# A change to a kernel

A Trainium2 kernel in raw Bass. Each change is traced through the code before it is run; then its result is given, and at the end why.

## The inputs

From the reference program:

~~~python
kernel_name = 'mk_gnn_ffn_d2_gnn_r32_11a4a8'
~~~

The reference program's inputs, by name, type and shape:

~~~text
x: float32 [256, 512]
src: int32 [8448]
dst: int32 [8448]
edge_type_4: int32 [8448]
edge_weight: float32 [8448]
L0_gnn_W: float32 [512, 512]
L0_gnn_b: float32 [512]
L0_gnn_diffusion_weights: float32 [4]
L0_ffn_ln1_g: float32 [512]
L0_ffn_ln1_b: float32 [512]
L0_ffn_Wq: float32 [512, 512]
L0_ffn_bq: float32 [512]
L0_ffn_Wk: float32 [512, 512]
L0_ffn_bk: float32 [512]
L0_ffn_Wv: float32 [512, 512]
L0_ffn_bv: float32 [512]
L0_ffn_Wo: float32 [512, 512]
L0_ffn_bo: float32 [512]
L0_ffn_gate_W: float32 [512, 8]
L0_ffn_gate_b: float32 [8]
L0_ffn_W1: float32 [8, 512, 2048]
L0_ffn_b1: float32 [8, 2048]
L0_ffn_W2: float32 [8, 2048, 512]
L0_ffn_b2: float32 [8, 512]
L1_gnn_W_self: float32 [512, 512]
L1_gnn_b_self: float32 [512]
L1_gnn_W_rel: float32 [4, 512, 512]
L1_gnn_b_rel: float32 [4, 512]
L1_gnn_ln1_g: float32 [512]
L1_gnn_ln1_b: float32 [512]
L1_gnn_ln2_g: float32 [512]
L1_gnn_ln2_b: float32 [512]
L1_gnn_W_ffn1: float32 [512, 1024]
L1_gnn_b_ffn1: float32 [1024]
L1_gnn_W_ffn2: float32 [1024, 512]
L1_gnn_b_ffn2: float32 [512]
L1_ffn_W: float32 [7, 160, 160]
L1_ffn_b: float32 [7, 160]
~~~

## The kernel

This version passes the check below. Parts that the changes do not touch are left out, as marked.

~~~python
from contextlib import ExitStack
import numpy as np
import concourse.bass as bass
from concourse import mybir
ALU = mybir.AluOpType
ACT = mybir.ActivationFunctionType
F32 = mybir.dt.float32
BF16 = mybir.dt.bfloat16
F16 = mybir.dt.float16
I32 = mybir.dt.int32
AX_X = mybir.AxisListType.X
ds = bass.ds
P = 128
N = 256
D = 512
NT = N // P
KD = D // P
H, HD = 8, 64
NE, FF = 8, 2048
NF = FF // P
R = 4
F2 = 2 * D
NF2 = F2 // P
# ... lines 24 to 26 left out
NG = CH // GC
GX = NE - 2
GPE = 3
EARLY = NG - GX * GPE
WD = 32
NW = N // WD
UNROLL = 11
# ... lines 34 to 39 stand in the diff
ROUND = 12582912.0
SLOT = 4096
V_BQ, V_BK, V_BF1, V_GA, V_GB = 0, 4, 8, 16, 22
NV = 28
# ... lines 44 to 47 left out
def build(nc, a):
    with ExitStack() as ctx:
        def sb(name, shape, dt=F32):
            return ctx.enter_context(nc.sbuf_tensor(name, shape, dt))
        def sem(name):
            return ctx.enter_context(nc.semaphore(name))
        ps = ctx.enter_context(nc.psum_tensor("ps", [P, 8, 512], F32))
# ... lines 55 to 57 left out
        xn = sb("xn", [P, NT, D])
        xnT = sb("xnT", [P, KD, N])
        rel = sb("rel", [P, NT, N * R])
        iota = sb("iota", [P, N * R], F16)
        ident = sb("ident", [P, P])
# ... lines 63 to 67 left out
        vec = sb("vec", [P, NV])
# ... lines 69 to 98 left out
        feat = sb("feat", [P, 2, NT, 3])
# ... lines 100 to 102 left out
        def view(base, at, shape, dt=None):
# ... lines 104 to 110 left out
        KW = KD * D
        W0, Wq, Wk, Wv, Wo = (view(pre, i * KW, (KD, D)) for i in range(5))
        s6, s7 = ring[:, 6, :], ring[:, 7, :]
        qT, kT, vR, oR = (view(s6, i * 1024, sh) for i, sh in enumerate(((KD, N), (KD, N), (NT, D), (NT, D))))
        oT = xnT
        B, S, A, M1, Q = (view(s7, i * 512, (NT, N)) for i in range(5))
# ... lines 117 to 121 left out
        sortT = view(pre, NF * N, (KD, 2 * N))
# ... lines 123 to 139 left out
        Wf1 = view(ring[:, 3, :], 0, (KD, F2))
        Wf2 = view(ring[:, 4, :], 0, (NF2, D))
        GWA = view(ring[:, 5, :], 0, (GL, GE))
        GWB = view(ring[:, 5, :], GL * GE, (GL, GE))
        GW0 = ring[0:3, 5, 2 * GL * GE:2 * GL * GE + GE]
        UT = view(pre, 0, (KD, R, N))
        hT = view(pre, NF * N, (NF2, N))
        ghA = pre[:, NF * N + NF2 * N:NF * N + NF2 * N + 4 * N].rearrange("p (l q n) -> p l q n", l=2, q=2)
        ghB = pre[:, NF * N + NF2 * N + 4 * N:NF * N + NF2 * N + 8 * N].rearrange("p (l q n) -> p l q n", l=2, q=2)
        h0T = pre[0:3, NF * N + NF2 * N + 8 * N:NF * N + NF2 * N + 10 * N]
        outrow = view(pre, NF * N, (NT, D))
        x_in, edge_in, w0_in, small_in, rows_in, gate_in = map(sem, ("x_in", "edge_in", "w0_in", "small_in", "rows_in", "gate_in"))
        qkvo_in = [sem(f"w{c}_in") for c in "qkvo"]
# ... lines 153 to 155 left out
        wrel_in, wself_in, wf1_in, wf2_in, gw_in, rowsb_in = map(
# ... lines 157 to 160 left out
        dve_step = sem("dve_step")
# ... lines 162 to 164 left out
        b_ready, bt_done, a_ready, m1_done, m1_ready, m2_done, q2_ready, h_out, h_row, h_scaled, l0_done = map(sem, (
            "b_ready", "bt_done", "a_ready", "m1_done", "m1_ready", "m2_done", "q2_ready", "h_out", "h_row", "h_scaled",
            "l0_done"))
        sum0, mean0, sq0, rstd0 = map(sem, ("sum0", "mean0", "sq0", "rstd0"))
        xn0_ready, xt0_done, xt0_ready = map(sem, ("xn0_ready", "xt0_done", "xt0_ready"))
# ... lines 170 to 182 stand in the diff
            sem, ("o_done", "gate_done", "gate_max", "gate_exp", "route_ready", "cum_done", "cnt_ready", "perm_ready"))
        sort_done, sort_ready, permt_done, permt_ready = map(sem, ("sort_done", "sort_ready", "permt_done", "permt_ready"))
        srcoh_built, relrhs_built, win_done, win_added = map(
            sem, ("srcoh_built", "relrhs_built", "win_done", "win_added"))
        dstf_ready = sem("dstf_ready")
        dstt_done, span_ready, spant_done, win_ready = map(sem, ("dstt_done", "span_ready", "spant_done", "win_ready"))
        group_built, group_done, group_added = map(sem, ("group_built", "group_done", "group_added"))
        deg_done, rel_ready = sem("deg_done"), sem("rel_ready")
        h_done, hid_ready, e2_done, outs_ready = map(sem, ("h_done", "hid_ready", "e2_done", "outs_ready"))
        outst_done, rows_ready, rows_ready_act, l0ffn_done = map(sem, ("outst_done", "rows_ready", "rows_ready_act", "l0ffn_done"))
# ... lines 193 to 201 stand in the diff
        def by_width(eng, n, run):
            with eng.If(n < WIDTHS[0] + 1):
                run(WIDTHS[0])
# ... lines 205 to 208 left out
        def _(sp):
# ... lines 210 to 212 left out
            for n, w in enumerate((Wq, Wk, Wv, Wo)):
                sp.dma_start(w, a["Wqkvo"][n].rearrange("(k p) n -> p k n", p=P)).then_inc(qkvo_in[n], 16)
# ... lines 215 to 225 left out
            sp.wait_ge(ort_done, 2)
            load_slot(0, 6)
            sp.wait_ge(group_done, EARLY)
# ... lines 229 to 247 left out
            sp.dma_start(Wf1, a["W_f1"].rearrange("(k p) n -> p k n", p=P)).then_inc(wf1_in, 16)
# ... lines 249 to 251 left out
            sp.dma_start(GWA, a["GW"].rearrange("l p n -> p l n")).then_inc(gw_in, 16)
            sp.dma_start(GWB, a["GWB"].rearrange("l p n -> p l n")).then_inc(gw_in, 16)
            sp.dma_start(GW0, a["GW0"]).then_inc(gw_in, 16)
# ... lines 255 to 259 left out
        def _(pool):
# ... lines 261 to 267 left out
            nc.gpsimd.tensor_scalar(ln0[:, 1, :], ln0[:, 4, :], 1.0 / D, EPS, ALU.mult, ALU.add).then_inc(pool_step, 1)
# ... lines 269 to 273 left out
            nc.gpsimd.memset(ident[:], 0.0).then_inc(pool_step, 1)
# ... lines 275 to 288 left out
            for t in range(NT):
                nc.gpsimd.memset(rel[:, t, :], 0.0).then_inc(group_added, 1)
# ... lines 291 to 295 left out
            for n in range(NT * 6):
                if n == NT:
                    pool.wait_ge(k_done, 1)
                    nc.gpsimd.memset(sortT[:, :, N:2 * N], 0.0).then_inc(zeroed, 1)
# ... lines 300 to 304 left out
                nc.gpsimd.tensor_scalar(vpe[:, t:t + 1], mv[:, t, 1:2], EPS, None, ALU.add).then_inc(pool_step, 1)
# ... lines 306 to 309 left out
        def _(act):
            act.dma_start(x[:], a["x"].rearrange("(t p) d -> p t d", p=P)).then_inc(x_in, 16)
            act.dma_start(vec[:], a["vec"]).then_inc(small_in, 16)
# ... lines 313 to 317 left out
            for t in range(NT):
                ins = nc.scalar.activation(xn[:, t, :], x[:, t, :], ACT.Identity, accum_out=ln0[:, 3, t:t + 1])
# ... lines 320 to 322 left out
            for t in range(NT):
                ins = nc.scalar.activation(xn[:, t, :], x[:, t, :], ACT.Square, bias=ln0[:, 0, t:t + 1],
# ... lines 325 to 328 left out
            for t in range(NT):
                ins = nc.scalar.activation(xn[:, t, :], x[:, t, :], ACT.Identity, bias=ln0[:, 5, t:t + 1],
# ... lines 331 to 333 left out
            nc.scalar.activation(xnT[:], ps[:, 2:4, :].rearrange("p b (k n) -> p (b k) n", k=2), ACT.Copy).then_inc(xt0_ready, 1)
            act.wait_ge(rows_in, 32)
            for t in range(NT):
                act.wait_ge(h_out, t + 1)
                nc.scalar.activation(hR[:, t, :], ps[:, 4 + t, :], ACT.Copy).then_inc(h_row, 1)
# ... lines 339 to 352 stand in the diff
                act.wait_ge(neg_max, h + 1)
                if h >= 3:
                    act.wait_ge(probt_done, h - 2)
                for t in range(NT):
                    ins = nc.scalar.activation(prob[:, h % 3, t, :], ps[:, h % 3, t * N:(t + 1) * N], ACT.Exp,
                                               bias=sm[:, h % 3, t:t + 1], accum_out=attsum[:, t, h:h + 1])
                ins.then_inc(exp_done, 1)
            exponentials(0)
            exponentials(1)
            for h in range(H):
                if h % 2 == 0:
                    act.wait_ge(probt_done, h + 1)
                    if h >= 2:
                        act.wait_ge(av_done, h - 1)
                    nc.scalar.activation(probT[:, 0], ps[:, 3, :].rearrange("p (u n) -> p u n", u=NT), ACT.Copy)\
# ... lines 368 to 376 stand in the diff
                                           accum_out=sm[:, 6, t:t + 1])
            ins.then_inc(gate_exp, 1)
            nc.scalar.activation(tables[:, 0:1], nhalf[:, 0:1], ACT.Gelu_apprx_tanh)
            act.wait_ge(sort_done, 1)
            nc.scalar.activation(sortT[:, 2:4, 0:N], ps[:, 3, :].rearrange("p (k n) -> p k n", k=2), ACT.Copy)\
                .then_inc(sort_ready_act, 1)
            act.wait_ge(cnt_ready, 1)
            with act.Fori(0, NE // 2) as i:
                for s in range(2):
                    e = 2 * i + s
                    n = act.value_load(cnt[0:1, ds(NE + e, 1)], min_val=0, max_val=N)
                    def gelus(w):
                        act.wait_ge(ebias_in[s], 16 * i + 16)
                        act.wait_ge(e2_done, e + 1)
                        for f in range(NF):
                            act.wait_ge(h_done, e * NF + f + 1)
                            nc.scalar.activation(hidT[:, f, 0:w], ps[:, f % HB, 0:w], ACT.Gelu_apprx_tanh,
                                                 bias=ebias[:, s, f:f + 1]).then_inc(hid_ready, 1)
                    by_width(act, n, gelus)
# ... lines 396 to 412 stand in the diff
            def adj_chunk(c, s, **flags):
                pe.wait_ge(adj_built, c + 1)
# ... lines 415 to 428 stand in the diff
            def project(t):
                for k in range(KD):
                    mm(ps[:, 4 + t, :], xnT[:, k, t * P:(t + 1) * P], W0[:, k, :], start=k == 0, stop=False)
                mm(ps[:, 4 + t, :], ones[0:1, :], b0row, start=False, stop=True).then_inc(h_out, 1)
# ... lines 433 to 437 left out
            for k in range(KD):
                for t in range(NT):
                    at = (k % 2) * N + t * P
                    ins = nc.tensor.transpose(ps[:, 2 + k // 2, at:at + P], xn[:, t, k * P:(k + 1) * P], ident[:])
# ... lines 442 to 450 left out
            for t in range(NT):
                for u in range(NT):
                    ins = nc.tensor.transpose(ps[:, 6, t * N + u * P:t * N + (u + 1) * P], B[:, u, t * P:(t + 1) * P], ident[:])
            ins.then_inc(bt_done, 1)
            project(1)
            for src, bank, ready, done in ((S, 7, a_ready, m1_done), (M1, 6, m1_ready, m2_done)):
                pe.wait_ge(ready, 1)
                for t in range(NT):
                    for m in range(NT):
                        ins = mm(ps[:, bank, t * N:(t + 1) * N], A[:, m, t * P:(t + 1) * P], src[:, m, :],
                                 start=m == 0, stop=m == NT - 1)
                ins.then_inc(done, 1)
            pe.wait_ge(h_row, NT)
            pe.wait_ge(q2_ready, 1)
            for t in range(NT):
                for k in range(NT):
                    ins = mm(ps[:, 2 + t, :], Q[:, k, t * P:(t + 1) * P], hR[:, k, :], start=k == 0, stop=k == NT - 1)
# ... lines 468 to 482 stand in the diff
                    for m in range(2):
                        ins = nc.tensor.transpose(ps[0:1, 7, m * CH:(m + 1) * CH], span[:, m:m + 1], ident[0:CH, 0:CH])
                    ins.then_inc(spant_done, 1)
            def values(t):
                for k in range(KD):
                    ins = mm(ps[:, 6 + t, :], xnT[:, k, t * P:(t + 1) * P], Wv[:, k, :], start=k == 0, stop=k == KD - 1)
                ins.then_inc(v_done, 1)
            def scores(h):
                p0, j = HD * (h % 2), h // 2
                if h >= 3:
                    pe.wait_ge(exp_done, h - 2)
                for t in range(NT):
                    ins = mm(ps[:, h % 3, t * N:(t + 1) * N], qT[p0:p0 + HD, j, t * P:(t + 1) * P], kT[p0:p0 + HD, j, :],
                             start=True, stop=True)
                ins.then_inc(score_done, 1)
            def weighted(h):
                pe.wait_ge(probt_ready[h % 2], h // 2 + 1)
                for t in range(NT):
                    for u in range(NT):
                        ins = mm(ps[:, 6 + t, h * HD:(h + 1) * HD], probT[:, h % 2, u, t * P:(t + 1) * P],
                                 vR[:, u, h * HD:(h + 1) * HD], start=u == 0, stop=u == NT - 1)
                ins.then_inc(av_done, 1)
            pe.wait_ge(qkvo_in[2], 16)
# ... lines 506 to 512 left out
            for h in range(H):
                if h + 2 < H:
                    scores(h + 2)
                pe.wait_ge(exp_done, h + 1)
                if h >= 2:
                    pe.wait_ge(probt_ready[h % 2], h // 2)
                for t in range(NT):
                    for u in range(NT):
                        ins = nc.tensor.transpose(ps[:, 3 + h % 2, u * N + t * P:u * N + (t + 1) * P],
                                                  prob[:, h % 3, t, u * P:(u + 1) * P], ident[:])
                ins.then_inc(probt_done, 1)
                if h == 1:
                    pe.wait_ge(v_ready, 1)
# ... lines 526 to 540 stand in the diff
                        ins = mm(out[:, t * WD * R:(t + 1) * WD * R], sources[:, c, t * P:(t + 1) * P],
                                 weights[:, c, :], start=c == 0, stop=c == GC - 1)
                return ins
            def early_group(g):
# ... lines 545 to 557 stand in the diff
            ins.then_inc(gate_done, 1)
            for g in range(EARLY // 2, EARLY):
                early_group(g)
            pe.wait_ge(route_ready, 1)
            for t in range(NT):
                for u in range(t + 1):
                    mm(ps[:, 5, t * NE:(t + 1) * NE], (trib if u == t else onesb)[:], picks[:, u, 1, :], start=u == 0, stop=False)
                for u in range(NT):
                    mm(ps[:, 5, t * NE:(t + 1) * NE], onesb[:], picks[:, u, 0, :], start=False, stop=u == NT - 1)
            for u in range(NT):
                ins = mm(ps[:, 5, NT * NE:(NT + 2) * NE], onesb[:], picks[:, u].rearrange("p a e -> p (a e)"),
# ... lines 569 to 571 left out
            for j in range(KD):
                for k in range(NT):
                    ins = mm(ps[:, 2 + j // 2, (j % 2) * N:(j % 2 + 1) * N], xn[:, k, j * P:(j + 1) * P], perm[:, k, :],
# ... lines 575 to 577 left out
            ins.then_inc(sort_done, 1)
            pe.wait_ge(sort_ready, 1)
# ... lines 580 to 646 left out
            def back():
                pe.wait_ge(rel_ready, 1)
                for t in range(NT):
                    for u in range(NT):
                        ins = nc.tensor.transpose(ps[:, HB, u * N + t * P:u * N + (t + 1) * P], perm[:, t, u * P:(u + 1) * P],
                                                  ident[:])
# ... lines 653 to 656 left out
            for u in range(NT):
                for j in range(KD):
                    ins = nc.tensor.transpose(ps[:, u, j * P:(j + 1) * P], outsT[:, j, u * P:(u + 1) * P], ident[:])
# ... lines 660 to 662 left out
            for t in range(NT):
                for u in range(NT):
                    if t == 0 and u == 1:
# ... lines 666 to 683 stand in the diff
                for k in range(KD):
                    mm(ps[:, 2 + t, :], xnT[:, k, t * P:(t + 1) * P], Wself[:, k, :], start=False, stop=False)
            pe.wait_ge(wrel_in, 16)
            pe.wait_ge(ut_ready, 2 * KD)
            for t in range(NT):
                for r in range(R):
# ... lines 690 to 741 stand in the diff
            steps = [0]
            def link(ins):
# ... lines 744 to 747 left out
            def measure(src, t):
                link(V.bn_stats(stats[:, t, :], src[:, t, :]))
                norms[0] += 1
                V.bn_aggr(mv[:, t, :], stats[:, t, :]).then_inc(ln_var, 1)
            def normalise(src, t, width=D):
                measure(src, t)
                dve.wait_ge(ln_rstd, norms[0])
                return V.tensor_scalar(xn[:, t, 0:width], src[:, t, 0:width], mv[:, t, 0:1], rstd[:, t:t + 1], ALU.subtract, ALU.mult)
            def normalise_affine(out, t, gain, shift):
                measure(xn, t)
                dve.wait_ge(ln_var, norms[0])
# ... lines 759 to 767 stand in the diff
            dve.wait_ge(dstf_ready, 1)
            link(V.tensor_copy(key[:], edge_i[:, 2, :]))
            link(V.scalar_tensor_tensor(key[:], dstf[:], float(R), key[:], ALU.mult, ALU.add))
# ... lines 771 to 790 left out
            link(V.tensor_reduce(sm[:, 8, :], S, AX_X, ALU.add))
# ... lines 792 to 801 left out
            link(V.scalar_tensor_tensor(Q, M1, misc[:, M_DW + 2:M_DW + 3], Q, ALU.mult, ALU.add))
            dve.wait_ge(m2_done, 1)
            V.scalar_tensor_tensor(Q, ps[:, 6, :].rearrange("p (t n) -> p t n", t=NT), misc[:, M_DW + 3:M_DW + 4], Q,
                                   ALU.mult, ALU.add).then_inc(q2_ready, 1)
            dve.wait_ge(x_in, 16)
            for t in range(NT):
                dve.wait_ge(h_scaled, t + 1)
                dve.wait_ge(l0_done, t + 1)
# ... lines 810 to 816 stand in the diff
            dve.wait_ge(xn_ready, NT)
            dve.wait_ge(xt_done, 2)
            link(V.tensor_tensor(xn[:], xn[:], rowsA[:, RA_BO, :].unsqueeze(1).broadcast_to([P, NT, D]), ALU.add))
# ... lines 820 to 826 stand in the diff
            for m, op in enumerate((ALU.min, ALU.max)):
                link(V.tensor_reduce(winf[:, m, :], ps[0:1, 7, m * CH:(m + 1) * CH].rearrange("p (g c) -> p g c", c=GC), AX_X, op))
# ... lines 829 to 831 left out
            V.tensor_scalar(win[:, 0:NG], winf[:, 0, :], float(R), None, ALU.mult)
# ... lines 833 to 838 left out
            def weights(out, first, col):
                for c in range(GC):
                    ins = V.tensor_scalar(out[:, c, :], iota[:, ds(col, WD * R)], key[:, ds(first + c, 1)],
                                          edge_w[:, ds(first + c, 1)], ALU.is_equal, ALU.mult)
                return ins
            def add_window(bank, col, at=0):
                part = rel[:, :, ds(col, WD * R)]
                return V.tensor_tensor(part, ps[:, bank, at:at + NT * WD * R].rearrange("p (t n) -> p t n", t=NT), part, ALU.add)
# ... lines 847 to 852 left out
            def row_max(h):
                dve.wait_ge(score_done, h + 1)
                link(V.tensor_reduce(sm[:, 4, :], ps[:, h % 3, :].rearrange("p (t n) -> p t n", t=NT), AX_X, ALU.max))
                V.tensor_scalar(sm[:, h % 3, :], sm[:, 4, :], -1.0, None, ALU.mult).then_inc(neg_max, 1)
                dve.wait_ge(neg_max, h + 1)
# ... lines 858 to 860 left out
            V.tensor_tensor(vR, ps[:, 6:8, :], rowsA[:, RA_BV, :].unsqueeze(1).broadcast_to([P, NT, D]), ALU.add).then_inc(v_ready, 1)
            for h in range(H):
                if h + 2 < H:
                    row_max(h + 2)
                if h % 2 == 1:
                    dve.wait_ge(probt_done, h + 1)
                    if h >= 2:
                        dve.wait_ge(av_done, h - 1)
                    V.tensor_copy(probT[:, 1], ps[:, 4, :].rearrange("p (u n) -> p u n", u=NT)).then_inc(probt_ready[1], 1)
            dve.wait_ge(exp_done, H)
            link(V.reciprocal(attsum[:], attsum[:]))
            dve.wait_ge(av_done, H)
# ... lines 873 to 884 stand in the diff
            link(V.tensor_reduce(sm[:, 4, :], g8[:, 0], AX_X, ALU.max))
            V.tensor_scalar(sm[:, 5, :], sm[:, 4, :], -1.0, None, ALU.mult).then_inc(gate_max, 1)
# ... lines 887 to 903 left out
            link(V.tensor_reduce(sm[:, 9, :], g8[:, 3], AX_X, ALU.add))
            for t in range(NT):
                ins = V.tensor_scalar(perm[:, t, :], iota[:, 0:N], sm[:, 9, t:t + 1], None, ALU.is_equal)
            ins.then_inc(perm_ready, 1)
            for g in range(EARLY):
# ... lines 909 to 915 stand in the diff
                    n, b = EARLY + e * GPE + m, (s * GPE + m) % 2
                    sources(srcoh[b], n * GC)
                    weights(relrhs[b], n * GC, window(n)).then_inc(group_built, 1)
                def add(m):
                    n, b = EARLY + e * GPE + m, (s * GPE + m) % 2
# ... lines 921 to 924 left out
                if groups:
                    build(0)
                    for m in range(1, GPE):
                        build(m)
                        add(m - 1)
                    add(GPE - 1)
# ... lines 931 to 962 left out
            with dve.If(wide > 0):
                dve.wait_ge(group_added, NG + NT)
                V.memset(rel[:], 0.0).then_inc(rel_cleared, 1)
                dve.wait_ge(rel_cleared, 1)
                with dve.Fori(0, NG) as g:
                    sources(srcoh[0], g * GC).then_inc(srcoh_built, 1)
                    with dve.Fori(0, NW) as w:
                        weights(relrhs[0], g * GC, w * (WD * R)).then_inc(relrhs_built, 1)
                        dve.wait_ge(win_done, g * NW + w + 1)
                        add_window(HB, w * (WD * R)).then_inc(win_added, 1)
# ... lines 973 to 981 left out
            V.tensor_copy(sorted_rows[:, 0, :], ps[:, 0, :]).then_inc(rows_ready, 1)
            for t in range(NT):
# ... lines 984 to 990 stand in the diff
                V.tensor_copy(UT[:, f, :, c * P:(c + 1) * P], ps[:, 4 + n % 4, :].rearrange("p (d r) -> p r d", r=R))\
                    .then_inc(ut_ready, 1)
            dve.wait_ge(rowsb_in, 32)
            for t in range(NT):
                dve.wait_ge(h1_done, t + 1)
# ... lines 996 to 1002 stand in the diff
            link(V.tensor_tensor(x[:], x[:], rowsB[:, RB_B2, :].unsqueeze(1).broadcast_to([P, NT, D]), ALU.add))
            for t in range(NT):
                dve.wait_ge(f2_done, t + 1)
                link(V.tensor_tensor(xn[:, t, :], ps[:, 2 + t, :], xn[:, t, :], ALU.add))
                link(normalise_affine(x, t, rowsB[:, RB_G2, :], x[:, t, :]))
                link(normalise(x, t, P))
                link(V.scalar_tensor_tensor(nib[:, t], xn[:, t, 64:128].rearrange("p (a b) -> p a b", a=4), 0.5,
# ... lines 1010 to 1012 left out
                link(V.tensor_scalar(nib[:, t, :, 1], nibm[:, t], -1.0, 16.0, ALU.mult, ALU.add))
                for q in range(2):
# ... lines 1015 to 1035 stand in the diff
            link(V.tensor_scalar(res[:], res[:], 15.0, None, ALU.min))
            for q in range(2):
                for t in range(NT):
                    link(V.tensor_scalar(oh16[:, q * NT + t, :], iota[:, 0:16], res[:, q, t:t + 1], m2[:, t:t + 1],
                                         ALU.is_equal, ALU.mult))
            for q in range(2):
                for t in range(NT):
                    o = outrow[:, t, P + 16 * q:P + 16 * (q + 1)]
                    ins = V.tensor_tensor(o, o, oh16[:, q * NT + t, :], ALU.add)
            ins.then_inc(out_ready, 1)
def kernel(**inputs):
# ... lines 1047 to 1052 left out
    def columns(v):
        return v.reshape(-1, P).T
# ... lines 1055 to 1094 left out
~~~

## The check

Each version is built for the chip and then run in the instruction-level simulator with its race detector on. The run must end, and the outputs must be finite and agree with the reference within bounds. A version can fail by a data race, a semaphore race, a deadlock, NaN or inf, wrong values, a read of memory that it has not written, or a refusal by the build. The simulator fills memory that was never written with NaN and refuses most reads of bytes that still belong to an earlier tile.

## Change 1, to the kernel above

~~~diff
--- before.py
+++ after.py
@@ -34,6 +34,7 @@
 WIDTHS = (128, 256)
 GE, GL = 160, 7
 GA, GB = P, GE - P
+LAG = 3
 OPCODE = 27
 RESULT = 2
 EPS = 1e-5
@@ -170,13 +171,11 @@
         zeroed = sem("zeroed")
         rel_cleared = sem("rel_cleared")
         xn_ready = sem("xn_ready")
-        xt_done = sem("xt_done")
-        xt_ready, xt_ready_act = sem("xt_ready"), sem("xt_ready_act")
+        xt_done, xt_ready = sem("xt_done"), sem("xt_ready")
         q_done, k_done, v_done = sem("q_done"), sem("k_done"), sem("v_done")
         q_ready, k_ready, v_ready = sem("q_ready"), sem("k_ready"), sem("v_ready")
-        score_done, neg_max, exp_done, probt_done, av_done, or_ready, ort_done, ot_ready, ot_ready_act = map(
-            sem, ("score_done", "neg_max", "exp_done", "probt_done", "av_done", "or_ready", "ort_done", "ot_ready",
-                  "ot_ready_act"))
+        score_done, neg_max, exp_done, probt_done, av_done, or_ready, ort_done, ot_ready = map(
+            sem, ("score_done", "neg_max", "exp_done", "probt_done", "av_done", "or_ready", "ort_done", "ot_ready"))
         probt_ready = [sem("probt_even_ready"), sem("probt_odd_ready")]
         sort_ready_act = sem("sort_ready_act")
         o_done, gate_done, gate_max, gate_exp, route_ready, cum_done, cnt_ready, perm_ready = map(
@@ -193,9 +192,8 @@
         u_done, ut_ready, h1_done = sem("u_done"), sem("ut_ready"), sem("h1_done")
         f1_done, f1_ready, f2_done = sem("f1_done"), sem("f1_ready"), sem("f2_done")
         feat_ready, feat_done, h0_ready = sem("feat_ready"), sem("feat_done"), sem("h0_ready")
-        ga_done = [sem(f"ga{q}_done") for q in range(2)]
-        gact_ready = [sem(f"gact{q}_ready") for q in range(2)]
-        gdve_ready = [sem(f"gdve{q}_ready") for q in range(2)]
+        layer_done = [sem(f"layer_tile{t}_done") for t in range(NT)]
+        units_ready = [sem(f"units_tile{t}_ready") for t in range(NT)]
         g_done = sem("g_done")
         out_ready = sem("out_ready")
         HB = 2
@@ -339,14 +337,15 @@
                 act.wait_ge(h_row, t + 1)
                 nc.scalar.activation(xn[:, t, :], hR[:, t, :], ACT.Copy, scale=misc[:, M_DW:M_DW + 1]).then_inc(h_scaled, 1)
             act.wait_ge(small_in, 48)
-            def columns(bank, n):
-                act.wait_ge(xt_done, 2 * n + 2)
-                nc.scalar.activation(xnT[:, 2:4, :], ps[:, bank + 1, :].rearrange("p (k n) -> p k n", k=2), ACT.Copy)\
-                    .then_inc(xt_ready_act, 1)
-            columns(0, 0)
+            def columns(dst, bank, t, transposed, count, ready):
+                act.wait_ge(transposed, count)
+                nc.scalar.activation(dst[:, :, t * P:(t + 1) * P], ps[:, bank + t, :].rearrange("p (k n) -> p k n", k=KD),
+                                     ACT.Copy).then_inc(ready, 1)
+            for t in range(NT):
+                columns(xnT, 0, t, xt_done, t + 1, xt_ready)
             act.wait_ge(k_done, 1)
             for j in range(KD):
-                ins = nc.scalar.activation(kT[:, j, :], ps[:, 4 + j // 2, (j % 2) * N:(j % 2 + 1) * N], ACT.Identity,
+                ins = nc.scalar.activation(kT[:, j, :], ps[:, 2 + j // 2, (j % 2) * N:(j % 2 + 1) * N], ACT.Identity,
                                            bias=vec[:, V_BK + j:V_BK + j + 1])
             ins.then_inc(k_ready, 1)
             def exponentials(h):
@@ -368,9 +367,10 @@
                         .then_inc(probt_ready[0], 1)
                 if h + 2 < H:
                     exponentials(h + 2)
-            act.wait_ge(ort_done, 2)
-            nc.scalar.activation(oT[:, 2:4, :], ps[:, 1, :].rearrange("p (k n) -> p k n", k=2), ACT.Copy).then_inc(ot_ready_act, 1)
-            columns(2, 1)
+            for t in range(NT):
+                columns(oT, 0, t, ort_done, t + 1, ot_ready)
+            for t in range(NT):
+                columns(xnT, 2, t, xt_done, NT + t + 1, xt_ready)
             act.wait_ge(gate_max, 1)
             for t in range(NT):
                 ins = nc.scalar.activation(g8[:, 1, t, :], g8[:, 0, t, :], ACT.Exp, bias=sm[:, 5, t:t + 1],
@@ -396,17 +396,24 @@
             act.wait_ge(outst_done, NT)
             nc.scalar.activation(sorted_rows[:, 1, :], ps[:, 1, :], ACT.Copy).then_inc(rows_ready_act, 1)
             nc.scalar.activation(tables[:, 1:2], nhalf[:, 0:1], ACT.Gelu)
-            columns(0, 2)
-            columns(0, 3)
-            for f in range(NF2):
-                act.wait_ge(f1_done, f + 1)
-                nc.scalar.activation(hT[:, f, :], ps[:, 4 + f % 4, 0:N], ACT.Gelu,
+            for t in range(NT):
+                columns(xnT, 0, t, xt_done, NT * 2 + t + 1, xt_ready)
+            columns(xnT, 0, 0, xt_done, NT * 3 + 1, xt_ready)
+            for n in range(NT * NF2):
+                t, f = divmod(n, NF2)
+                if n == NF2 - 2:
+                    columns(xnT, 0, 1, xt_done, NT * 3 + 2, xt_ready)
+                act.wait_ge(f1_done, n + 1)
+                nc.scalar.activation(hT[:, f, t * P:(t + 1) * P], ps[:, 4 + n % 4, 0:P], ACT.Gelu,
                                      bias=vec[:, V_BF1 + f:V_BF1 + f + 1]).then_inc(f1_ready, 1)
+            act.wait_ge(feat_done, 1)
+            nc.scalar.activation(h0T[:, 0:N], ps[0:3, 4, 0:N], ACT.Copy).then_inc(h0_ready, 1)
             for l in range(GL - 1):
-                for q in range(2):
-                    act.wait_ge(ga_done[q], l + 1)
-                    nc.scalar.activation(ghA[:, l % 2, q, :], ps[:, 2 * q, 0:N], ACT.Relu,
-                                         bias=vec[:, V_GA + l:V_GA + l + 1]).then_inc(gact_ready[q], 1)
+                act.wait_ge(layer_done[0], l + 1)
+                nc.scalar.activation(ghA[:, l % 2, 0, :], ps[:, 0, 0:N], ACT.Relu,
+                                     bias=vec[:, V_GA + l:V_GA + l + 1]).then_inc(units_ready[0], 1)
+                nc.scalar.activation(ghB[0:GB, l % 2, 0, :], ps[0:GB, 1, 0:N], ACT.Relu,
+                                     bias=vec[0:GB, V_GB + l:V_GB + l + 1]).then_inc(units_ready[0], 1)
         @block.tensor
         def _(pe):
             mm = nc.tensor.matmul
@@ -415,14 +422,11 @@
                 for t in range(NT):
                     ins = mm(ps[:, t, 0:N], onehot[:, s, 0, t * P:(t + 1) * P], onehot[:, s, 1, :], **flags)
                 ins.then_inc(adj_used, 1)
-            def transposes(bank, src, n, ready, done):
-                for t in range(NT):
-                    pe.wait_ge(ready, NT * n + t + 1)
-                    for k in range(KD):
-                        at = (k % 2) * N + t * P
-                        ins = nc.tensor.transpose(ps[:, bank + k // 2, at:at + P], src[:, t, k * P:(k + 1) * P], ident[:])
-                        if t == NT - 1 and k % 2 == 1:
-                            ins.then_inc(done, 1)
+            def transposes(bank, src, t, ready, count, done):
+                pe.wait_ge(ready, count)
+                for k in range(KD):
+                    ins = nc.tensor.transpose(ps[:, bank + t, k * P:(k + 1) * P], src[:, t, k * P:(k + 1) * P], ident[:])
+                ins.then_inc(done, 1)
             def adj_turn(first, start=False, stop=False):
                 for s in range(UNROLL):
                     adj_chunk(first + s, s, start=start and s == 0, stop=stop and s == UNROLL - 1)
@@ -468,15 +472,22 @@
                 ins.then_inc(l0_done, 1)
             pe.wait_ge(dstf_ready, 1)
             nc.tensor.transpose(ps[0:CH, 6, 0:P], dstf[:], ident[:]).then_inc(dstt_done, 1)
-            transposes(0, xn, 0, xn_ready, xt_done)
-            pe.wait_ge(xt_ready, 1)
-            pe.wait_ge(xt_ready_act, 1)
-            for n, (w, bank, done) in enumerate(((Wq, 2, q_done), (Wk, 4, k_done))):
-                pe.wait_ge(qkvo_in[n], 16)
+            def project_columns(w, bank, at, size):
                 for j in range(KD):
                     for k in range(KD):
-                        ins = mm(ps[:, bank + j // 2, (j % 2) * N:(j % 2 + 1) * N], w[:, k, j * P:(j + 1) * P],
-                                 xnT[:, k, :], start=k == 0, stop=k == KD - 1)
+                        to = (j % 2) * N + at
+                        ins = mm(ps[:, bank + j // 2, to:to + size], w[:, k, j * P:(j + 1) * P],
+                                 xnT[:, k, at:at + size], start=k == 0, stop=k == KD - 1)
+                return ins
+            for n, (w, bank, done) in enumerate(((Wq, 4, q_done), (Wk, 2, k_done))):
+                pe.wait_ge(qkvo_in[n], 16)
+                if n == 0:
+                    for t in range(NT):
+                        transposes(0, xn, t, xn_ready, t + 1, xt_done)
+                        pe.wait_ge(xt_ready, t + 1)
+                        ins = project_columns(w, bank, t * P, P)
+                else:
+                    ins = project_columns(w, bank, 0, N)
                 ins.then_inc(done, 1)
                 if n == 0:
                     pe.wait_ge(span_ready, 1)
@@ -526,15 +537,14 @@
                 if h >= 1:
                     weighted(h - 1)
             weighted(H - 1)
-            transposes(0, oR, 0, or_ready, ort_done)
             pe.wait_ge(qkvo_in[3], 16)
-            pe.wait_ge(ot_ready, 1)
-            pe.wait_ge(ot_ready_act, 1)
-            for t in range(NT):
+            for t in range(NT):
+                transposes(0, oR, t, or_ready, t + 1, ort_done)
+            for t in range(NT):
+                pe.wait_ge(ot_ready, t + 1)
                 for k in range(KD):
                     ins = mm(ps[:, 4 + t, :], oT[:, k, t * P:(t + 1) * P], Wo[:, k, :], start=k == 0, stop=k == KD - 1)
                 ins.then_inc(o_done, 1)
-            pe.wait_ge(xn_ready, 3)
             def group_window(out, sources, weights):
                 for t in range(NT):
                     for c in range(GC):
@@ -545,13 +555,14 @@
                 pe.wait_ge(group_built, g + 1)
                 at = g % 2 * N
                 group_window(ps[:, 6 + g // 2, at:at + N], early_srcoh[g], early_relrhs[g]).then_inc(group_done, 1)
-            for g in range(EARLY // 2):
-                early_group(g)
-            transposes(2, xn, 1, xn_ready, xt_done)
-            pe.wait_ge(xt_ready, 2)
-            pe.wait_ge(xt_ready_act, 2)
             pe.wait_ge(gate_in, 16)
-            for t in range(NT):
+            early_group(0)
+            transposes(2, xn, 0, xn_ready, NT + 1, xt_done)
+            early_group(1)
+            for t in range(NT):
+                if t == 1:
+                    transposes(2, xn, t, xn_ready, NT + 2, xt_done)
+                pe.wait_ge(xt_ready, NT + t + 1)
                 for k in range(KD):
                     ins = mm(ps[:, 4, t * NE:(t + 1) * NE], xnT[:, k, t * P:(t + 1) * P], gatew[:, k, :],
                              start=k == 0, stop=k == KD - 1)
@@ -666,18 +677,24 @@
                         pe.wait_ge(rows_ready_act, 1)
                     ins = mm(ps[:, 2 + t, :], permT[:, u, t * P:(t + 1) * P], sorted_rows[:, u, :], start=u == 0, stop=u == NT - 1)
                 ins.then_inc(l0ffn_done, 1)
-            transposes(0, xn, 2, xn_ready, xt_done)
+            def neighbours(n, u, **flags):
+                f, c = divmod(n, 2)
+                return mm(ps[:, 4 + n % 4, :], xn[:, u, f * P:(f + 1) * P], rel[:, u, c * 512:(c + 1) * 512], **flags)
             pe.wait_ge(rel_ready, 1)
-            for n in range(2 * KD):
-                f, c = divmod(n, 2)
-                if n >= 4:
-                    pe.wait_ge(ut_ready, n - 3)
+            for u in range(NT):
+                pe.wait_ge(xn_ready, NT * 2 + u + 1)
+                for n in range(4):
+                    ins = neighbours(n, u, start=u == 0, stop=u == NT - 1)
+                    if u == NT - 1:
+                        ins.then_inc(u_done, 1)
+            for n in range(4, 2 * KD):
+                pe.wait_ge(ut_ready, n - 3)
                 for u in range(NT):
-                    ins = mm(ps[:, 4 + n % 4, :], xn[:, u, f * P:(f + 1) * P], rel[:, u, c * 512:(c + 1) * 512],
-                             start=u == 0, stop=u == NT - 1)
+                    ins = neighbours(n, u, start=u == 0, stop=u == NT - 1)
                 ins.then_inc(u_done, 1)
-            pe.wait_ge(xt_ready, 3)
-            pe.wait_ge(xt_ready_act, 3)
+            for t in range(NT):
+                transposes(0, xn, t, xn_ready, NT * 2 + t + 1, xt_done)
+            pe.wait_ge(xt_ready, NT * 3)
             pe.wait_ge(wself_in, 16)
             for t in range(NT):
                 mm(ps[:, 2 + t, :], rsum5[:, t * P:(t + 1) * P], biasR, start=True, stop=False)
@@ -690,52 +707,64 @@
                     for k in range(KD):
                         ins = mm(ps[:, 2 + t, :], UT[:, k, r, t * P:(t + 1) * P], Wrel[:, r, k, :],
                                  start=False, stop=r == R - 1 and k == KD - 1)
+                    if t == 1 and r == R - 2:
+                        transposes(0, xn, 0, xn_ready, NT * 3 + 1, xt_done)
                 ins.then_inc(h1_done, 1)
-            transposes(0, xn, 3, xn_ready, xt_done)
-            pe.wait_ge(xt_ready, 4)
-            pe.wait_ge(xt_ready_act, 4)
             pe.wait_ge(wf1_in, 16)
-            for f in range(NF2):
-                if f >= 4:
-                    pe.wait_ge(f1_ready, f - 3)
+            for n in range(NT * NF2):
+                t, f = divmod(n, NF2)
+                if n == NF2 - 2:
+                    transposes(0, xn, 1, xn_ready, NT * 3 + 2, xt_done)
+                if f == 0:
+                    pe.wait_ge(xt_ready, NT * 3 + t + 1)
+                if n >= 4:
+                    pe.wait_ge(f1_ready, n - 3)
                 for k in range(KD):
-                    ins = mm(ps[:, 4 + f % 4, 0:N], Wf1[:, k, f * P:(f + 1) * P], xnT[:, k, :], start=k == 0, stop=k == KD - 1)
+                    ins = mm(ps[:, 4 + n % 4, 0:P], Wf1[:, k, f * P:(f + 1) * P], xnT[:, k, t * P:(t + 1) * P],
+                             start=k == 0, stop=k == KD - 1)
                 ins.then_inc(f1_done, 1)
             pe.wait_ge(wf2_in, 16)
-            pe.wait_ge(f1_ready, NF2)
             for t in range(NT):
                 for f in range(NF2):
+                    if t == 0:
+                        pe.wait_ge(f1_ready, NF2 + f + 1)
                     ins = mm(ps[:, 2 + t, :], hT[:, f, t * P:(t + 1) * P], Wf2[:, f, :], start=f == 0, stop=f == NF2 - 1)
                 ins.then_inc(f2_done, 1)
-            for t in range(NT):
+            def features(t):
                 pe.wait_ge(feat_ready, t + 1)
                 for q in range(2):
-                    ins = nc.tensor.transpose(ps[0:3, 4, q * N + t * P:q * N + (t + 1) * P], feat[:, q, t, :], ident[:])
-            ins.then_inc(feat_done, 1)
-            pe.wait_ge(h0_ready, 1)
+                    at = t * N + q * P
+                    ins = nc.tensor.transpose(ps[0:3, 4, at:at + P], feat[:, q, t, :], ident[:])
+                ins.then_inc(feat_done, 1)
+            def layer(l, t):
+                if l == 0:
+                    pe.wait_ge(h0_ready, t + 1)
+                    mm(ps[:, 2 * t, 0:N], GW0[:, 0:GA], h0T[:, t * N:(t + 1) * N], start=True, stop=True)
+                    mm(ps[0:GB, 2 * t + 1, 0:N], GW0[:, GA:GE], h0T[:, t * N:(t + 1) * N], start=True, stop=True)\
+                        .then_inc(layer_done[t], 1)
+                    return
+                pe.wait_ge(units_ready[t], 2 * l)
+                hA, hB = ghA[:, (l - 1) % 2, t, :], ghB[:, (l - 1) % 2, t, :]
+                if l < GL - 1:
+                    mm(ps[:, 2 * t, 0:N], GWA[:, l, 0:GA], hA, start=True, stop=False)
+                    mm(ps[:, 2 * t, 0:N], GWB[:, l, 0:GA], hB, start=False, stop=True)
+                    mm(ps[0:GB, 2 * t + 1, 0:N], GWA[:, l, GA:GE], hA, start=True, stop=False)
+                    mm(ps[0:GB, 2 * t + 1, 0:N], GWB[:, l, GA:GE], hB, start=False, stop=True).then_inc(layer_done[t], 1)
+                else:
+                    for q in range(2):
+                        o = ps[:, 5, q * NT + t:q * NT + t + 1]
+                        mm(o, hA[:, q * P:(q + 1) * P], GWA[:, l, RESULT:RESULT + 1], start=True, stop=False)
+                        ins = mm(o, hB[:, q * P:(q + 1) * P], GWB[:, l, RESULT:RESULT + 1], start=False, stop=True)
+                    ins.then_inc(g_done, 1)
             pe.wait_ge(gw_in, 48)
-            for q in range(2):
-                mm(ps[:, 2 * q, 0:N], GW0[:, 0:GA], h0T[:, q * N:(q + 1) * N], start=True, stop=True)
-                mm(ps[0:GB, 2 * q + 1, 0:N], GW0[:, GA:GE], h0T[:, q * N:(q + 1) * N], start=True, stop=True)\
-                    .then_inc(ga_done[q], 1)
-            for l in range(1, GL - 1):
-                for q in range(2):
-                    pe.wait_ge(gact_ready[q], l)
-                    pe.wait_ge(gdve_ready[q], l)
-                    hA, hB = ghA[:, (l - 1) % 2, q, :], ghB[:, (l - 1) % 2, q, :]
-                    mm(ps[:, 2 * q, 0:N], GWA[:, l, 0:GA], hA, start=True, stop=False)
-                    mm(ps[:, 2 * q, 0:N], GWB[:, l, 0:GA], hB, start=False, stop=True)
-                    mm(ps[0:GB, 2 * q + 1, 0:N], GWA[:, l, GA:GE], hA, start=True, stop=False)
-                    mm(ps[0:GB, 2 * q + 1, 0:N], GWB[:, l, GA:GE], hB, start=False, stop=True).then_inc(ga_done[q], 1)
-            l = GL - 1
-            for q in range(2):
-                pe.wait_ge(gact_ready[q], l)
-                pe.wait_ge(gdve_ready[q], l)
-                for t in range(NT):
-                    o = ps[:, 5, q * NT + t:q * NT + t + 1]
-                    mm(o, ghA[:, (l - 1) % 2, q, t * P:(t + 1) * P], GWA[:, l, RESULT:RESULT + 1], start=True, stop=False)
-                    ins = mm(o, ghB[:, (l - 1) % 2, q, t * P:(t + 1) * P], GWB[:, l, RESULT:RESULT + 1], start=False, stop=True)
-            ins.then_inc(g_done, 1)
+            features(0)
+            for l in range(GL + LAG):
+                if l < GL:
+                    layer(l, 0)
+                if l == LAG:
+                    features(1)
+                if l >= LAG:
+                    layer(l - LAG, 1)
         @block.vector
         def _(dve):
             V = nc.vector
@@ -759,9 +788,6 @@
                 link(V.scalar_tensor_tensor(xn[:, t, :], xn[:, t, :], mv[:, t, 0:1], gain, ALU.subtract, ALU.mult))
                 dve.wait_ge(ln_rstd, norms[0])
                 return V.scalar_tensor_tensor(out[:, t, :], xn[:, t, :], rstd[:, t:t + 1], shift, ALU.mult, ALU.add)
-            def columns(dst, bank, transposed, count, ready):
-                dve.wait_ge(transposed, count)
-                V.tensor_copy(dst[:, 0:2, 0:N], ps[:, bank, :].rearrange("p (k n) -> p k n", k=2)).then_inc(ready, 1)
             dve.wait_ge(edge_in, 32)
             link(V.tensor_copy(srcf[:], edge_i[:, 0, :]))
             V.tensor_copy(dstf[:], edge_i[:, 1, :]).then_inc(dstf_ready, 1)
@@ -810,7 +836,6 @@
                 link(V.scalar_tensor_tensor(xn[:, t, :], ps[:, 2 + t, :], sm[:, 9, t:t + 1], xn[:, t, :], ALU.mult, ALU.add))
                 link(V.scalar_tensor_tensor(x[:, t, :], xn[:, t, :], 0.0, x[:, t, :], ALU.max, ALU.add))
                 normalise(x, t).then_inc(xn_ready, 1)
-            columns(xnT, 0, xt_done, 1, xt_ready)
             dve.wait_ge(dstt_done, 1)
             V.tensor_reduce(span[:, 0:1], ps[0:CH, 6, 0:P], AX_X, ALU.min)
             V.tensor_reduce(span[:, 1:2], ps[0:CH, 6, 0:P], AX_X, ALU.max).then_inc(span_ready, 1)
@@ -820,7 +845,7 @@
             dve.wait_ge(small_in, 48)
             dve.wait_ge(q_done, 1)
             for j in range(KD):
-                ins = V.tensor_scalar(qT[:, j, :], ps[:, 2 + j // 2, (j % 2) * N:(j % 2 + 1) * N],
+                ins = V.tensor_scalar(qT[:, j, :], ps[:, 4 + j // 2, (j % 2) * N:(j % 2 + 1) * N],
                                       vec[:, V_BQ + j:V_BQ + j + 1], HD ** -0.5, ALU.add, ALU.mult)
             ins.then_inc(q_ready, 1)
             dve.wait_ge(spant_done, 1)
@@ -873,12 +898,10 @@
             for t in range(NT):
                 V.tensor_tensor(oR[:, t, :].rearrange("p (h d) -> p h d", h=H), ps[:, 6 + t, :].rearrange("p (h d) -> p h d", h=H),
                                 attsum[:, t, :].unsqueeze(2).broadcast_to([P, H, HD]), ALU.mult).then_inc(or_ready, 1)
-            columns(oT, 0, ort_done, 1, ot_ready)
             for t in range(NT):
                 dve.wait_ge(o_done, t + 1)
                 link(V.tensor_tensor(xn[:, t, :], ps[:, 4 + t, :], xn[:, t, :], ALU.add))
                 normalise_affine(xn, t, rowsA[:, RA_G, :], rowsA[:, RA_B, :]).then_inc(xn_ready, 1)
-            columns(xnT, 2, xt_done, 3, xt_ready)
             dve.wait_ge(gate_done, 1)
             link(V.tensor_tensor(g8[:, 0], ps[:, 4, 0:NT * NE].rearrange("p (t e) -> p t e", t=NT),
                                  misc[:, M_GATE:M_GATE + NE].unsqueeze(1).broadcast_to([P, NT, NE]), ALU.add))
@@ -909,7 +932,8 @@
                 dve.wait_ge(group_done, g + 1)
                 dve.wait_ge(group_added, g + NT)
                 add_window(6 + g // 2, early_windows[g], g % 2 * N).then_inc(group_added, 1)
-            columns(sortT, 2, sort_done, 1, sort_ready)
+            dve.wait_ge(sort_done, 1)
+            V.tensor_copy(sortT[:, 0:2, 0:N], ps[:, 2, :].rearrange("p (k n) -> p k n", k=2)).then_inc(sort_ready, 1)
             def expert(i, s, groups, between=None):
                 e = 2 * i + s
                 def build(m):
@@ -984,7 +1008,6 @@
                 dve.wait_ge(l0ffn_done, t + 1)
                 link(V.scalar_tensor_tensor(x[:, t, :], ps[:, 2 + t, :], sm[:, 7, t:t + 1], x[:, t, :], ALU.mult, ALU.add))
                 normalise(x, t).then_inc(xn_ready, 1)
-            columns(xnT, 0, xt_done, 5, xt_ready)
             for n in range(2 * KD):
                 f, c = divmod(n, 2)
                 dve.wait_ge(u_done, n + 1)
@@ -996,7 +1019,6 @@
                 link(V.tensor_tensor(xn[:, t, :], ps[:, 2 + t, :], xn[:, t, :], ALU.add))
                 normalise_affine(xn, t, rowsB[:, RB_G1, :], rowsB[:, RB_B1, :]).then_inc(xn_ready, 1)
             link(V.memset(ghB, 0.0))
-            columns(xnT, 0, xt_done, 7, xt_ready)
             dve.wait_ge(xn_ready, NT * 4)
             dve.wait_ge(xt_done, 8)
             link(V.tensor_tensor(xn[:], xn[:], rowF2.unsqueeze(1).broadcast_to([P, NT, D]), ALU.add))
@@ -1015,21 +1037,22 @@
                     V.tensor_tensor(feat[:, q, t, 0:2], nib[:, t, q::2, 0], nib[:, t, q::2, 1], ALU.mult)
                     ins = V.tensor_copy(feat[:, q, t, 2:3], xn[:, t, 2 + OPCODE:3 + OPCODE])
                 ins.then_inc(feat_ready, 1)
+            dve.wait_ge(feat_done, NT)
+            V.tensor_copy(h0T[:, N:2 * N], ps[0:3, 4, N:2 * N]).then_inc(h0_ready, 1)
             link(V.tensor_scalar(m2[:], xn[:, :, 0], 0.5, None, ALU.is_ge))
             link(V.tensor_scalar(sm[:, 0, :], xn[:, :, 1], 0.5, 2.0, ALU.is_ge, ALU.mult))
             link(V.tensor_tensor(m2[:], m2[:], sm[:, 0, :], ALU.mult))
-            dve.wait_ge(feat_done, 1)
-            V.tensor_copy(h0T, ps[0:3, 4, :]).then_inc(h0_ready, 1)
             for t in range(NT):
                 ins = V.tensor_scalar(xn[:, t, P:D], x[:, t, P:D], mv[:, t, 0:1], rstd[:, t:t + 1], ALU.subtract, ALU.mult)
             link(ins)
             link(V.tensor_tensor(outrow, x[:], xn[:], ALU.add))
             for l in range(GL - 1):
-                for q in range(2):
-                    dve.wait_ge(ga_done[q], l + 1)
-                    V.tensor_scalar(ghB[0:GB, l % 2, q, :], ps[0:GB, 2 * q + 1, 0:N], vec[0:GB, V_GB + l:V_GB + l + 1], 0.0,
-                                    ALU.add, ALU.max).then_inc(gdve_ready[q], 1)
-            dve.wait_ge(g_done, 1)
+                dve.wait_ge(layer_done[1], l + 1)
+                V.tensor_scalar(ghA[:, l % 2, 1, :], ps[:, 2, 0:N], vec[:, V_GA + l:V_GA + l + 1], 0.0,
+                                ALU.add, ALU.max).then_inc(units_ready[1], 1)
+                V.tensor_scalar(ghB[0:GB, l % 2, 1, :], ps[0:GB, 3, 0:N], vec[0:GB, V_GB + l:V_GB + l + 1], 0.0,
+                                ALU.add, ALU.max).then_inc(units_ready[1], 1)
+            dve.wait_ge(g_done, NT)
             link(V.tensor_scalar(res[:], ps[:, 5, 0:2 * NT].rearrange("p (q t) -> p q t", q=2), misc[:, M_B6:M_B6 + 1], ROUND,
                                  ALU.add, ALU.add))
             link(V.tensor_scalar(res[:], res[:], -ROUND, 0.0, ALU.add, ALU.max))
~~~

### Trace

1. Hunks in order.
   - LAG = 3 is added.
   - `xt_ready_act` and `ot_ready_act` are removed. `ga_done`, `gact_ready` and `gdve_ready` become `layer_done[t]` and `units_ready[t]`.
   - ACT `columns` now evacuates one row tile per call, all KD blocks, from bank `bank + t`. It takes over every xnT/oT copy that DVE `columns` made.
   - Q moves to banks 4,5 and K to banks 2,3.
   - ACT: per-tile GELU into hT, the first half of h0T, and both unit halves of tile 0.
   - PE: `transposes` per tile, `project_columns`, the Wo phase, the gate phase with early groups, `neighbours`, FFN1 by tile, `features`/`layer` with a lag.
   - DVE: `columns` removed, qT read from banks 4,5, a direct sortT copy, second half of h0T, tile 1 units, `g_done` NT.

2. Tile layout. `transposes` writes `ps[:, bank + t, k * P:(k + 1) * P]`. `columns` reads it as `(k n)`, k=4, n=128, into `dst[:, :, t * P:(t + 1) * P]`. Block k, tile t lands at xnT[:, k, tP:]. Shapes agree: [128,4,128] on both sides.

3. Counts on `xt_done`. The old code added two per call; the new code adds one per tile, so the phases end at 2, 4, 6, 8. ACT waits 1,2; 3,4 (`NT + t + 1`); 5,6; 7 and 8. DVE's unchanged `wait_ge(xt_done, 2)` and `wait_ge(xt_done, 8)`, each before an overwrite of xn, still mean both tiles were read. SP's `ort_done, 2` also still means both.

4. First phase. Does a bank still have a reader?
   - Transposes of tile 0 write bank 0 after `xn_ready` 1. The adjacency values there were consumed before Q, xn and x were formed.
   - Q goes to banks 4,5, last read by ACT into hR; `pe.wait_ge(h_row, NT)` covers both.
   - K goes to banks 2,3, last read by DVE before `xn_ready` 2, which tile 1's transposes wait for.
   - ACT overwrites xnT after xt_done 1. The previous xnT readers, both `project` calls, precede those transposes, and the Trainium skill's TensorE page has matmuls starting and completing in program order.

5. Does the Q/K swap collide later? scores(2) writes bank 2, but any score needs kT, whose `k_ready` follows all K reads. Transposed probabilities use banks 3 and 4, held by K and Q until kT and qT are written. The waits before the first score lie in lines 506 to 512, left out. Their operand needs are the same qT and kT, and nothing printed opens a new gap.

6. Open accumulation groups: `project_columns` runs k=0..3 to completion before another start in that bank. A later start clears bits, not data, so the tile 0 columns stay.

7. Attention output. Transposes to banks 0,1 follow `exp_done` 8, so scores 6 (bank 0) and 7 (bank 1) have been read. oT is xnT; its earlier readers on PE are done. Tile t's Wo product waits `ot_ready` t+1 and writes bank 4+t; bank 4's probabilities were copied before weighted(7) and bank 5's Q before scores. ACT writing oT tile 1 while PE reads tile 0 touches disjoint columns.

8. Gate. `pe.wait_ge(xn_ready, 3)` is gone before early_group(0). Bank 6 was last read for oR, and both oR transposes already waited `or_ready` 1 and 2; `group_built` covers the operands. Banks 6 and 7 via `6 + g // 2` hold at most four early groups. Calls 0 and 1 equal the old `range(EARLY // 2)` when EARLY is 4. CH and GC are left out, but the later `range(EARLY // 2, EARLY)` and two-bank packing fit that. transposes(2, xn, 0) writes bank 2 after all exps. The tile 0 gate product writes bank 4 after xn_ready 3, so DVE has read bank 4; tile 1 work on DVE reads bank 5. Final xt_ready is 4.
   - The `gate_in` wait moved ahead of two groups; its DMA is in left-out lines. Wo's DMA is printed near SP's start, so waiting for it before the transposes makes no cycle.

9. Neighbours. For u=0, n=0..3 open one group each in banks 4,5,6,7; u=1 closes them and increments `u_done` 1..4 in n order. Separate banks, so no start clears another's sum. xn tile 0 is read after xn_ready 5 while DVE writes xn tile 1 and reads bank 3. n=4 waits ut_ready 1, n=7 waits 4. Then transposes go to banks 0,1, whose rows were released by `rows_ready` and `rows_ready_act`. `xt_ready` 6 follows.

10. The inserted transpose at t=1, r=2 waits xn_ready 7, which DVE gives after h1_done 1, already issued at the end of t=0. Is there a cycle? DVE needs bank 2, rowsb and Pool's `ln_rstd`, and none of these waits for the inserted transpose. The group open in bank 3 is not touched by bank 0. ACT overwrites xnT tile 0 after xt_done 7; both Wself passes, the last readers, came earlier.

11. FFN1, 16 trips.
    - n=0 waits xt_ready 7. n=6: PE first transposes tile 1 (xn_ready 8); ACT, after f1_done 6, waits xt_done 8. PE had needed only f1_ready 2 by then, so both proceed.
    - n=8 waits xt_ready 8 and f1_ready 5. n=15 waits 12.
    - FFN2 tile 0, f=0 waits 9, f=7 waits 16; tile 1 reads only after 16. Banks 2,3 were released by xn_ready 8.

12. Features. at = tN + qP, and the final product reads `hA[:, q * P:(q + 1) * P]` into column qNT+t, matching the res view. ACT copies `ps[0:3, 4, 0:N]` after feat_done 1. PE writes bank 4 again in features(1), only after layer(0,0) saw h0_ready 1, so ACT's read has finished. All 16 GELUs released bank 4 before features(0).

13. `h0_ready` has two incrementers, ACT and DVE. Can DVE satisfy the wait for 1? DVE waits `feat_done` 2, which PE produces only after passing that wait. The wait for 2 needs both increments. Not ambiguous.

14. Layers. Tile 0 uses banks 0,1 (ACT), tile 1 banks 2,3 (DVE).
    - layer(1,0) waits units_ready[0] 2; layer(6,0) waits 12, exactly 6×2. Each unit increment on a tile comes from one engine in order.
    - Layer l reads slot (l-1)%2, while its output goes to l%2 after layer_done l+1; slot l%2's reader, layer l-1, is complete.
    - layer(0,1) runs at l=3 after features(1), whose feat_ready 2 shows DVE is finished with bank 3.
    - DVE blocked on feat_done 2 does not stop tile 0, since layers 1 to 3 need ACT alone.
    - The last trip is l=9, layer(6,1). `g_done` reaches 2. Bank 5 columns are closed one by one.

15. ghB rows 32 to 127 are read by PE. `link(V.memset(ghB, 0.0))` precedes feat_ready, and ACT's first ghB write comes after feat_done, so zeros stay below row 32 and no order is missing. New operands: ACT and DVE may read PSUM; all outputs are in SBUF; biases are vec[:, 16..21] and vec[0:32, 22..27], inside NV=28.

16. The h0T, m2 and outrow order on DVE: m2 uses xn columns 0 and 1, and only xn[:, t, P:D] is rewritten. outrow overlays hT, which PE finished before f2_done 2.

17. Nothing found fails. The riskiest new accesses are the shared `h0_ready` and bank 4 halves, closed by `dve.wait_ge(feat_done, NT)` and `pe.wait_ge(h0_ready, t + 1)`. What remains is left-out waits on counters whose totals changed, such as `f1_done`. The forecast is a pass.

Verdict before the run: it passes the check (chance of passing: 86 in 100).

### Result

The version passed the check.

## Why change 1 passed

A near version failed with a data race:

~~~text
PsumBankConflict: PSUM bank conflict (core 0): PE WRITE(ps) and the earlier DVE READ(ps) both use PSUM bank 3, partitions 0-31, and nothing orders them: the earlier instruction is DVE instruction #155 and engine PE is only synchronized with DVE instructions through #154.
[cut]
~~~

From that version to this one:

~~~diff
--- before.py
+++ after.py
@@ -346,5 +346,5 @@
             act.wait_ge(k_done, 1)
             for j in range(KD):
-                ins = nc.scalar.activation(kT[:, j, :], ps[:, 4 + j // 2, (j % 2) * N:(j % 2 + 1) * N], ACT.Identity,
+                ins = nc.scalar.activation(kT[:, j, :], ps[:, 2 + j // 2, (j % 2) * N:(j % 2 + 1) * N], ACT.Identity,
                                            bias=vec[:, V_BK + j:V_BK + j + 1])
             ins.then_inc(k_ready, 1)
@@ -480,5 +480,5 @@
                                  xnT[:, k, at:at + size], start=k == 0, stop=k == KD - 1)
                 return ins
-            for n, (w, bank, done) in enumerate(((Wq, 2, q_done), (Wk, 4, k_done))):
+            for n, (w, bank, done) in enumerate(((Wq, 4, q_done), (Wk, 2, k_done))):
                 pe.wait_ge(qkvo_in[n], 16)
                 if n == 0:
@@ -846,5 +846,5 @@
             dve.wait_ge(q_done, 1)
             for j in range(KD):
-                ins = V.tensor_scalar(qT[:, j, :], ps[:, 2 + j // 2, (j % 2) * N:(j % 2 + 1) * N],
+                ins = V.tensor_scalar(qT[:, j, :], ps[:, 4 + j // 2, (j % 2) * N:(j % 2 + 1) * N],
                                       vec[:, V_BQ + j:V_BQ + j + 1], HD ** -0.5, ALU.add, ALU.mult)
             ins.then_inc(q_ready, 1)
~~~

The most fragile place is the first per-tile projection. PE now projects tile 0 as soon as `xn_ready` is 1, while DVE is still forming tile 1. For t=1 DVE reads `ps[:, 2 + t, :]`, which is bank 3, and only afterwards gives `xn_ready` 2.

`project_columns` with a base bank of 2 writes banks 2 and 3 even for `at` 0, because `bank + j // 2` spans both banks. The near version put Q there with `(Wq, 2, q_done)`. Its message reports a PE write to bank 3 against DVE #155, with PE synchronized only through #154. Likely #154 is the `normalise` that gives `xn_ready` 1 and #155 is tile 1's first read of bank 3.

The line `((Wq, 4, q_done), (Wk, 2, k_done))` keeps this right, with the qT and kT reads moved to match. Banks 4 and 5 were last read into hR, and `pe.wait_ge(h_row, NT)` covers that. K reaches banks 2 and 3 only after `transposes(0, xn, t, xn_ready, t + 1, xt_done)` has waited for 2.

The deciding rule comes from the message, and the Trainium skill's PSUM page agrees: two engines on one bank and quadrant must be ordered, whatever the columns. A chip run of the near version was not run; that page describes a collision error.

The trace in hindsight. The forecast was right. Step 4 decided it: it places Q in banks 4,5 behind `h_row` and K in banks 2,3 behind `xn_ready` 2, which is exactly the ordering the near version lacked. Recounted: `xt_done` ends at 8, FFN1 has 16 trips with waits up to 12, `units_ready[0]` reaches 12, and the last trip is l=9. Step 17 ranked `h0_ready` and the bank 4 halves as riskiest, although the near version broke at step 4's place. Step 5 leaned on left-out lines before the first score, and step 8 on an EARLY of 4 that cannot be computed from the printed lines. The pass settles, for the simulator, those two doubts and step 17's doubt about unseen waits on counters.

To carry over. When a whole-tensor phase is split so that PE starts on tile 0 earlier, list every PSUM bank that the early part writes, and check that each bank's last reader on another engine is covered by the smaller wait count, even where the columns differ.
